# A change to a kernel

A Trainium2 kernel in raw Bass for eight cores. Each change is traced through the code before it is run; then its result is given, and at the end why.

## The inputs

From the reference program:

~~~python
kernel_name = 'mk_conv_preact_d1_conv_nchw128_cfd58e'
_drawn_inputs = setup_inputs
def setup_inputs(seed: int = 0):
    np.random.seed(seed)
    _w = jnp.asarray
    def _rec_inputs():
        import jax
        import jax.numpy as jnp
        _gk = jax.random.key(seed)
        x = -0.0003929 + 0.9999 * jax.random.normal(jax.random.fold_in(_gk, 1), (2, 128, 256, 256), jnp.float32)
        return x
    x = _rec_inputs()
    def _L0_conv_setup():
        import jax, jax.numpy as jnp
        import numpy as np
        BS = 4
        NH = 8
        DH = 32
        DIN = 128
        DOUT = 128
        H = 256
        W = 256
        B = 2
        key = jax.random.key(seed)
        k1, k2, k3 = jax.random.split(key, 3)
        x = jax.random.normal(k1, (B, DIN, H, W), jnp.float32)
        w_in = jax.random.normal(k2, (3 * NH * DH, DIN), jnp.float32) * 0.05
        b_in = jnp.full((3 * NH * DH,), 0.01, jnp.float32)
        w_out = jax.random.normal(k3, (DOUT, NH * DH), jnp.float32) * 0.05
        b_out = jnp.full((DOUT,), 0.01, jnp.float32)
        d = jnp.abs(jnp.arange(4 * BS, dtype=jnp.float32) - 2 * BS) ** 2.0
        vals = 1.0 / 16.0 * (d[:, None] + d[None, :]).reshape(-1)
        pce = jnp.tile(vals[None, :], (NH, 1)).astype(jnp.float32)
        return {'x': x, 'w_in': w_in, 'b_in': b_in, 'w_out': w_out, 'b_out': b_out, 'pce': pce}
    _L0_conv_all = _L0_conv_setup()
    _L0_conv_in = {k: v for k, v in _L0_conv_all.items() if k in ('w_in', 'b_in', 'w_out', 'b_out', 'pce', )}
    del _L0_conv_all
    return {
        "x": x,
        "L0_conv_w_in": _L0_conv_in["w_in"],
        "L0_conv_b_in": _L0_conv_in["b_in"],
        "L0_conv_w_out": _L0_conv_in["w_out"],
        "L0_conv_b_out": _L0_conv_in["b_out"],
        "L0_conv_pce": _L0_conv_in["pce"],
    }
def setup_inputs(seed=0):
    import zlib
    import numpy as np
    out = dict(_drawn_inputs(seed))
    spreads = {'L0_conv_b_in': (0.009999999776482582, 0.2), 'L0_conv_b_out': (0.009999999776482582, 0.2)}
    factors = {}
    for name, (base, spread) in spreads.items():
        noise = np.random.default_rng([zlib.crc32(name.encode()), seed]).standard_normal(out[name].shape)
        drawn = base * np.exp(spread * noise) if base else spread * noise
        out[name] = jnp.asarray(drawn.astype(out[name].dtype))
    for name, factor in factors.items():
        out[name] = (out[name] * factor).astype(out[name].dtype)
    return out
~~~

## The kernel

This version passes the check below.

~~~python
from contextlib import ExitStack
import concourse.bass as bass
from concourse import mybir
from concourse.alu_op_type import AluOpType as ALU
BATCH, CH, HEIGHT, WIDTH = 2, 128, 256, 256
HEADS, HEAD_DIM, BLOCK = 8, 32, 4
GROUP_CH = 4
EPS = 1e-5
SCALE = HEAD_DIM ** -0.5
PARTS = 128
HG = 2
HPG = HEADS // HG
HD = HEADS * HEAD_DIM
QB = BLOCK * BLOCK
WIN = 3 * BLOCK
WIN_KEYS = WIN * WIN
GROUP_Q = HPG * QB
STRIP = 2 * BLOCK
KROWS = STRIP + 2 * BLOCK
SPAN = 4 * BLOCK
QUADS = WIDTH // SPAN
PAIRS = QUADS // 2
PAIR_TOKENS = 2 * STRIP * SPAN
PAIR_BLOCKS = 2 * SPAN // BLOCK
KCOLS = WIDTH + 2 * BLOCK
WB = WIN // BLOCK
KB = KROWS // BLOCK
KCB = KCOLS // BLOCK
TILE_CB = PARTS // (KB * QB)
TILES = KCB // TILE_CB
PIECE = 2 * SPAN
PIECES = WIDTH // PIECE
PIECE_TOKENS = PIECE * STRIP
PIECE_CB = PIECE // BLOCK
BAND_B = STRIP // BLOCK
CB_KEYS = BAND_B * QB
PLAIN_ROWS, BLOCKED_ROWS = 0, 1
BLOCKED = 1.0e30
BIG = 3.0e38
CORES = 8
CORES_PER_IMAGE = CORES // BATCH
OWN_ROWS = HEIGHT // CORES_PER_IMAGE
STRIPS = OWN_ROWS // STRIP
BANDS = STRIPS + 1
ALL_PIECES = BANDS * PIECES
ALL_QUADS = STRIPS * QUADS
STAT_ROWS = 4
STAT_BUFS = 8
STAT_LOADS = HEIGHT // STAT_ROWS
STAT_PIECE = 512
STAT_PIECES = STAT_ROWS * WIDTH // STAT_PIECE
STAT_PARTS = (0, 3 * STAT_LOADS // 4, STAT_LOADS)
PT_OWN, PT_SHARED = 10, 6
WARM_UP, STAY_WARM = 40, 12
AHEAD = 3
LANES = 4
LOADED_EARLY = 4
EARLY = 2
def build(nc, x_image, x, x_own, w_in_t, b_in_c, w_out_t, b_out_c, pce, ident_d, group_avg_d, head_mask_d, edge_d, out):
    f32 = mybir.dt.float32
    f32r = mybir.dt.float32r
    ACT = mybir.ActivationFunctionType
    ctx = ExitStack()
    with ctx:
        def sb(name, shape, dtype=f32):
            return ctx.enter_context(nc.sbuf_tensor(name, shape, dtype))
        def pb(name):
            return ctx.enter_context(nc.psum_tensor(name, [PARTS, 512], f32))
        def sem(name):
            return ctx.enter_context(nc.semaphore(name))
        w_parts = sb("w_parts", [PARTS, 2, 3 * HD], f32r)
        w_out_parts = sb("w_out_parts", [PARTS, 2, HG, CH], f32r)
        b_in = sb("b_in", [PARTS, 3 * HG])
        b_out = sb("b_out", [PARTS, 1])
        ident = sb("ident", [PARTS, PARTS])
        group_avg = sb("group_avg", [PARTS, 2, PARTS])
        head_mask = sb("head_mask", [PARTS, 2])
        edge_block = sb("edge_block", [PARTS, 2])
        moments = sb("moments", [PARTS, 2, 2])
        var_eps = sb("var_eps", [PARTS, 1])
        minus_half = sb("minus_half", [PARTS, 1])
        norm = sb("norm", [PARTS, 3])
        b_all = sb("b_all", [PARTS, 3 * HG])
        bias_raw = sb("bias_raw", [PARTS, 2, WIN, WIN])
        bias_all = sb("bias_all", [PARTS, 2, 2, 3, WB, WB, QB])
        x_band = sb("x_band", [PARTS, 2, PIECES, PIECE_TOKENS])
        y_strip = sb("y_strip", [PARTS, 2, PAIRS, PAIR_TOKENS])
        xh_parts = sb("xh_parts", [PARTS, 2, 2, PIECE_TOKENS], f32r)
        k_all = sb("k_all", [PARTS, HG, KCB, KB, QB])
        q_all = sb("q_all", [PARTS, 2, HG, BAND_B, WIDTH // BLOCK, QB])
        v_stage = sb("v_stage", [PARTS, 2, 2, HD])
        v_all = sb("v_all", [PARTS, TILES, HD])
        raw_weights = v_stage[:].rearrange("p s h c -> p (s h c)")
        w_in = raw_weights[:, 0:3 * HD]
        w_out = raw_weights[:, 3 * HD:3 * HD + HG * CH].rearrange("p (g c) -> p g c", g=HG)
        stat_in = k_all[:].rearrange("p g c b k -> p (g c b k)")[:, 0:STAT_BUFS * STAT_ROWS * WIDTH].rearrange(
            "p (b n) -> p b n", b=STAT_BUFS)
        q_diag = sb("q_diag", [PARTS, 2, HG, 2, 4, 2 * QB])
        stats = q_diag[:].rearrange("p j g r i q -> p (j g r i q)")[:, 0:STAT_LOADS * STAT_PIECES * 6].rearrange(
            "p (a s) -> p a s", s=6)
        probs = sb("probs", [PARTS, 2, 2, 2, 2 * WB, KB, QB])
        minus_max = sb("minus_max", [PARTS, 2, 8])
        row_sum = sb("row_sum", [PARTS, 2, 8])
        inv_sum = sb("inv_sum", [PARTS, 2, 8])
        pt_sb = sb("pt_sb", [PARTS, 2 * PT_OWN + PT_SHARED, 2, HEADS, QB])
        o_parts = sb("o_parts", [PARTS, 2, HG, PAIR_TOKENS], f32r)
        kq_bank, v_bank, o_bank, y_bank = pb("kq_bank"), pb("v_bank"), pb("o_bank"), pb("y_bank")
        s_bank = [pb("s_bank0"), pb("s_bank1")]
        t_bank, th_bank = pb("t_bank"), pb("th_bank")
        loaded_const, bias_in, bias_swapped = sem("loaded_const"), sem("bias_in"), sem("bias_swapped")
        stat_loaded = [sem(f"stat_loaded{n}") for n in range(STAT_BUFS)]
        stat_read = sem("stat_read")
        dve_step, pool_step, tables_ready = sem("dve_step"), sem("pool_step"), sem("tables_ready")
        avg_in, avg_out, var_ready, rstd_ready = sem("avg_in"), sem("avg_out"), sem("var_ready"), sem("rstd_ready")
        mean_ready, mean_seen, bias_ready = sem("mean_ready"), sem("mean_seen"), sem("bias_ready")
        out_bias_made, out_bias_ready = sem("out_bias_made"), sem("out_bias_ready")
        cleared_pool = sem("cleared_pool")
        x_loaded = [sem(f"x_loaded{b}") for b in range(2)]
        x_piece, y_loaded, y_stored = (
            [sem(f"{name}{lane}") for lane in range(LANES)] for name in ("x_piece", "y_loaded", "y_stored"))
        xh_rounded, xh_split = sem("xh_rounded"), sem("xh_split")
        k_made, k_shifted, k_ready = sem("k_made"), sem("k_shifted"), sem("k_ready")
        q_made, q_biased, q_ready = sem("q_made"), sem("q_biased"), sem("q_ready")
        v_made, v_ready, v_shifted = sem("v_made"), sem("v_ready"), sem("v_shifted")
        v_placed = [sem("v_placed_even"), sem("v_placed_odd")]
        s_made, biased, exp_done, inverted, normed = (
            sem("s_made"), sem("biased"), sem("exp_done"), sem("inverted"), sem("normed"))
        t_made, pt_act, pt_dve = sem("t_made"), sem("pt_act"), sem("pt_dve")
        o_made, o_ready, o_split, y_made, y_ready = sem("o_made"), sem("o_ready"), sem("o_split"), sem("y_made"), sem("y_ready")
        N_CONST = 8
        N_BIAS = QB
        HALF_TILES = PIECE_CB // TILE_CB // 2
        V_MOVES = PIECE_CB // 2
        HALF = PARTS // TILE_CB
        PT_FULL, PT_LEFT, PT_RIGHT = (0, 4), (2, 6), (1, 5)
        def pt_place(J, place):
            own = J // 2 % 2 * PT_OWN
            if J % 2 == 0:
                return own + place
            return own + 8 + place if place < 2 else 2 * PT_OWN + place - 2
        PAIR_TILES = 2 * SPAN // BLOCK // TILE_CB
        V_SHIFTS = TILE_CB
        START = 64
        def at(n):
            return n + START
        def piece_number(b, k):
            return 2 * k + b if b < 2 else b * PIECES + k
        def band_and_piece(n):
            return (n % 2, n // 2) if n < 2 * PIECES else divmod(n, PIECES)
        PIECE_AT = {J: AHEAD + J for J in range(QUADS)}
        PIECE_AT |= {QUADS + 2 + 2 * m: n for m, n in enumerate(range(AHEAD + QUADS, ALL_PIECES))}
        LOAD_AT = {J - LOADED_EARLY: n for J, n in PIECE_AT.items() if n >= 2 * PIECES}
        STEPS = ALL_QUADS + 3
        def piece_seen(G, col):
            return piece_number(G + 1, min(col // PIECE, PIECES - 1))
        def q_bank(n):
            return kq_bank if n >= AHEAD else y_bank
        def slot(r, head):
            return head ^ 2 if r else head
        def window(par, i, r):
            return probs[:, par, i // 2, r, i % 2 * WB:(i % 2 + 1) * WB, r:r + WB, :].rearrange("p c b k -> p c (b k)")
        block = ctx.enter_context(nc.Block())
        @block.sync
        def _(sp):
            for produced in (*x_loaded, *x_piece, *y_loaded, *y_stored, *v_placed, v_shifted):
                sp.sem_inc(produced, START)
            def load_band(b):
                sp.dma_start(x_band[:, b], x[:, b]).then_inc(x_loaded[b], 16)
            def load_piece(n):
                b, k = band_and_piece(n)
                sp.wait_ge(xh_split, at(piece_number(b - 2, k) + 1))
                sp.wait_ge(x_piece[n % LANES], at(16 * ((n - 2 * PIECES) // LANES)))
                sp.dma_start(x_band[:, b % 2, k], x[:, b, k]).then_inc(x_piece[n % LANES], 16)
            def load_y(P):
                G, t = divmod(P, PAIRS)
                if G >= 2:
                    sp.wait_ge(y_stored[P % LANES], at(16 * ((P - 2 * PAIRS) // LANES + 1)))
                sp.wait_ge(y_loaded[P % LANES], at(16 * (P // LANES)))
                sp.dma_start(y_strip[:, G % 2, t], x_own[:, G, t]).then_inc(y_loaded[P % LANES], 16)
            def store_y(P):
                G, t = divmod(P, PAIRS)
                sp.wait_ge(y_ready, at(P + 1))
                sp.wait_ge(y_stored[P % LANES], at(16 * (P // LANES)))
                sp.dma_start(out[:, G, t], y_strip[:, G % 2, t]).then_inc(y_stored[P % LANES], 16)
            def place_v(n):
                b, k = band_and_piece(n)
                sp.wait_ge(v_ready, at(n + 1))
                sp.wait_ge(v_placed[n % 2], at(16 * V_MOVES * (n // 2)))
                if b >= 2:
                    sp.wait_ge(v_shifted, at(16 * V_SHIFTS * ((b - 2) * PAIRS + min(k + 2, PAIRS))))
                row0 = 0 if b == 0 else CB_KEYS
                for cb in range(PIECE_CB // 2):
                    tile, to = divmod(1 + k * PIECE_CB + cb, TILE_CB)
                    to = to * KB * QB + row0
                    sp.dma_start(v_all[to:to + CB_KEYS, tile:tile + HALF_TILES + 1:HALF_TILES],
                                 v_stage[cb * CB_KEYS:(cb + 1) * CB_KEYS, n % 2]).then_inc(v_placed[n % 2], 16)
            def shift_v(P):
                first = P % PAIRS * PAIR_TILES
                tiles = slice(first, first + PAIR_TILES if P % PAIRS < PAIRS - 1 else TILES)
                sp.wait_ge(o_made, at(P + 1))
                sp.wait_ge(v_shifted, at(16 * V_SHIFTS * P))
                for cb in range(TILE_CB):
                    to = cb * KB * QB
                    sp.dma_start(v_all[to:to + CB_KEYS, tiles],
                                 v_all[to + CB_KEYS:to + 2 * CB_KEYS, tiles]).then_inc(v_shifted, 16)
            consts = ((w_in, w_in_t), (w_out, w_out_t), (b_in[:], b_in_c), (b_out[:], b_out_c),
                      (ident[:], ident_d), (group_avg[:], group_avg_d), (head_mask[:], head_mask_d), (edge_block[:], edge_d))
            for n in range(STAT_LOADS):
                if n >= STAT_BUFS:
                    sp.wait_ge(stat_read, n - STAT_BUFS + 1)
                sp.dma_start(stat_in[:, n % STAT_BUFS, :], x_image[n]).then_inc(stat_loaded[n % STAT_BUFS], 16)
                if n == STAT_BUFS - 1:
                    for dst, src in consts:
                        sp.dma_start(dst, src).then_inc(loaded_const, 16)
            load_band(0)
            load_band(1)
            sp.wait_ge(cleared_pool, 2)
            for n in range(AHEAD):
                place_v(n)
            for J in range(STEPS):
                if J % 2 == 0 and 0 <= J // 2 - 2 < (STRIPS - 1) * PAIRS:
                    shift_v(J // 2 - 2)
                if J % 2 == 0 and J < ALL_QUADS:
                    load_y(J // 2)
                if J in LOAD_AT:
                    load_piece(LOAD_AT[J])
                if J in PIECE_AT:
                    place_v(PIECE_AT[J])
                if J % 2 == 1 and J >= 7:
                    store_y((J - 7) // 2)
            store_y(ALL_QUADS // 2 - 2)
            store_y(ALL_QUADS // 2 - 1)
            for lane in range(LANES):
                sp.wait_ge(y_stored[lane], at(16 * (ALL_QUADS // 2 // LANES)))
        @block.tensor
        def _(pe):
            for made in (k_made, q_made, v_made, s_made, t_made, o_made, y_made):
                pe.sem_inc(made, START)
            pe.wait_ge(loaded_const, 16 * N_CONST)
            pe.wait_ge(tables_ready, 1)
            pe.wait_ge(avg_in, 1)
            nc.tensor.matmul(o_bank[:, 0:2], group_avg[:, 0], moments[:, 0], start=True, stop=False)
            pe.wait_ge(stat_read, STAT_LOADS - 3)
            for m in range(WARM_UP):
                nc.tensor.transpose(t_bank[:, 0:PARTS], ident[:], ident[:])
            pe.wait_ge(avg_in, 2)
            nc.tensor.matmul(o_bank[:, 0:2], group_avg[:, 1], moments[:, 1], start=False, stop=True).then_inc(avg_out, 1)
            for m in range(STAY_WARM):
                nc.tensor.transpose(t_bank[:, 0:PARTS], ident[:], ident[:])
            pe.wait_ge(mean_ready, 1)
            for c in range(3 * HG):
                mm = nc.tensor.matmul(th_bank[:, c:c + 1], w_in[:, c * PARTS:(c + 1) * PARTS], norm[:, 2:3], start=True, stop=True)
            mm.then_inc(mean_seen, 1)
            PRODUCTS = ((0, 0), (0, 1), (1, 0))
            def project(bank, n, c0):
                for m, (x_part, w_part) in enumerate(PRODUCTS):
                    mm = nc.tensor.matmul(bank, w_parts[:, w_part, c0:c0 + PARTS], xh_parts[:, n % 2, x_part],
                                          start=m == 0, stop=m == len(PRODUCTS) - 1)
                return mm
            def project_k(n):
                pe.wait_ge(xh_split, at(n + 1))
                pe.wait_ge(k_ready, at(n))
                pe.wait_ge(q_biased, at(n))
                for g in range(HG):
                    mm = project(kq_bank[:, g * PIECE_TOKENS:(g + 1) * PIECE_TOKENS], n, (HG + g) * PARTS)
                mm.then_inc(k_made, 1)
            def project_q(n):
                pe.wait_ge(k_ready if n >= AHEAD else q_biased, at(n + 1 if n >= AHEAD else n))
                for g in range(HG):
                    mm = project(q_bank(n)[:, g * PIECE_TOKENS:(g + 1) * PIECE_TOKENS], n, g * PARTS)
                mm.then_inc(q_made, 1)
            def project_v(n):
                pe.wait_ge(v_ready, at(n))
                for half in range(2):
                    for m, (x_part, w_part) in enumerate(PRODUCTS):
                        mm = nc.tensor.matmul(
                            v_bank[:, half * HD:(half + 1) * HD],
                            xh_parts[:, n % 2, x_part, half * PARTS:(half + 1) * PARTS],
                            w_parts[:, w_part, 2 * HD:], start=m == 0, stop=m == len(PRODUCTS) - 1)
                mm.then_inc(v_made, 1)
            def scores(J, side):
                G, t = divmod(J, QUADS)
                if side == 0:
                    pe.wait_ge(q_ready, at(J + 1))
                    pe.wait_ge(k_ready, at(piece_seen(G, t * SPAN) + 1))
                else:
                    pe.wait_ge(k_ready, at(piece_seen(G, (t + 1) * SPAN) + 1))
                pe.wait_ge(biased, at(J * 8 + 4 * side))
                for i in (2 * side, 2 * side + 1):
                    cb = t * (SPAN // BLOCK) + i
                    to_key = WIN_KEYS * (i % 2)
                    for r in range(2):
                        for pair in range(HEADS // 2):
                            g, half = divmod(pair, 2)
                            rows = slice(half * HALF, (half + 1) * HALF)
                            to = 2 * QB * (pair ^ 1 if r else pair)
                            mm = nc.tensor.matmul(
                                s_bank[r][to:to + 2 * QB, to_key:to_key + WIN_KEYS],
                                q_diag[rows, J % 2, g, r, i],
                                k_all[rows, g, cb:cb + WB, r:r + WB, :].rearrange("p c b k -> p c (b k)"),
                                start=True, stop=True)
                mm.then_inc(s_made, 1)
            def transposes(J, pair):
                pe.wait_ge(normed, at(J * 8 + 4 * pair + 4))
                pe.wait_ge(pt_dve, at(J * 2 + pair))
                if pair == 0:
                    pe.wait_ge(out_bias_ready, 1)
                    pe.wait_ge(pt_act, at(J))
                for bank, place, cb in ((t_bank, 0, 0), (th_bank, pair, TILE_CB), (t_bank, 1, 2 * TILE_CB)):
                    keys_first = bank[:].rearrange("p (s r c) -> p s r c", s=2, r=2)
                    for r in range(2):
                        mm = nc.tensor.transpose(
                            keys_first[:, place, r],
                            probs[:, J % 2, pair, r, cb:cb + TILE_CB].rearrange("p c b k -> p (c b k)"), ident[:])
                mm.then_inc(t_made, 1)
            def weigh_v(J, g):
                G, t = divmod(J, QUADS)
                if g == 0:
                    pe.wait_ge(pt_act, at(J + 2))
                    pe.wait_ge(pt_dve, at(J * 2 + 4))
                    last = piece_seen(G, (t + 2) * SPAN)
                    for n in (last - 1, last):
                        pe.wait_ge(v_placed[n % 2], at(16 * V_MOVES * (n // 2 + 1)))
                    pe.wait_ge(o_split, at(J // 2))
                own, shared = pt_place(J, 0), pt_place(J + 1, 2)
                for m, (tile, place, i0, i1) in enumerate((
                        (2, own + 6, 2, 6), (0, own, 0, 2), (4, shared + 4, 6, 8), (1, own + 2, 0, 4), (3, shared, 4, 8))):
                    for h in range(HPG):
                        head = g * HPG + h
                        step = HEADS + slot(1, head) - head
                        p = pt_sb[:, place:place + i1 - i0].rearrange("p s r h q -> p s (r h) q")[:, :, head:head + step + 1:step]
                        o = o_bank[HEAD_DIM * h:HEAD_DIM * (h + 1), g * PAIR_TOKENS:(g + 1) * PAIR_TOKENS].rearrange(
                            "p (r i q) -> p i r q", r=2, i=PAIR_BLOCKS)
                        mm = nc.tensor.matmul(o[:, i0:i1], v_all[:, 2 * t + tile, head * HEAD_DIM:(head + 1) * HEAD_DIM], p,
                                              start=m == 0, stop=m == 4)
                if g == HG - 1:
                    mm.then_inc(o_made, 1)
            def project_out(J):
                pe.wait_ge(o_split, at(J // 2 + 1))
                pe.wait_ge(y_ready, at(J // 2))
                for m, (o_part, w_part) in enumerate(PRODUCTS):
                    for g in range(HG):
                        mm = nc.tensor.matmul(y_bank[:, 0:PAIR_TOKENS], w_out_parts[:, w_part, g], o_parts[:, o_part, g],
                                              start=m == 0 and g == 0, stop=m == len(PRODUCTS) - 1 and g == HG - 1)
                mm.then_inc(y_made, 1)
            def project_bias():
                pe.wait_ge(bias_ready, 1)
                for g in range(HG):
                    mm = nc.tensor.matmul(th_bank[:, 0:1], w_out[:, g], b_all[:, 2 * HG + g:2 * HG + g + 1],
                                          start=g == 0, stop=g == HG - 1)
                mm.then_inc(out_bias_made, 1)
            for n in range(AHEAD):
                if n == EARLY:
                    scores(0, 0)
                project_k(n)
                project_q(n)
                if n == 0:
                    project_bias()
                project_v(n)
            for J in range(STEPS):
                for side in range(2):
                    if J + side < ALL_QUADS:
                        scores(J + side, 1 - side)
                    if 0 <= J - 1 < ALL_QUADS:
                        transposes(J - 1, side)
                    if J % 2 == 1 and 0 <= J - 3 < ALL_QUADS:
                        weigh_v(J - 3, side)
                    if side == 0 and J in PIECE_AT:
                        project_k(PIECE_AT[J])
                        project_v(PIECE_AT[J])
                    if side == 1 and J in PIECE_AT:
                        project_q(PIECE_AT[J])
                if J % 2 == 0 and J >= 4:
                    project_out(J - 4)
        @block.scalar
        def _(act):
            for q in range(QB):
                ww, hh = q // BLOCK, q % BLOCK
                src = bass.AP(pce.tensor, 16 * (BLOCK - ww) + (BLOCK - hh), [[256, HEADS], [16, WIN], [1, WIN]])
                act.dma_start(bias_raw[q::QB, 0], src).then_inc(bias_in, 16)
            act.wait_ge(bias_in, 16 * N_BIAS)
            for pair in range(HEADS // 2):
                to, src = pair * 2 * QB, (pair ^ 1) * 2 * QB
                act.dma_start(bias_raw[to:to + 2 * QB, 1], bias_raw[src:src + 2 * QB, 0]).then_inc(bias_swapped, 16)
            act.wait_ge(loaded_const, 16 * N_CONST)
            for produced in (k_ready, q_biased, exp_done, pt_act, o_ready):
                act.sem_inc(produced, START)
            def keep_k(n):
                b, k = band_and_piece(n)
                act.wait_ge(k_made, at(n + 1))
                if b >= 2:
                    act.wait_ge(k_shifted, at(n - 2 * PIECES + 1))
                row0 = 0 if b == 0 else BAND_B
                for g in range(HG):
                    ins = nc.scalar.activation(
                        k_all[:, g, 1 + k * PIECE_CB:1 + (k + 1) * PIECE_CB, row0:row0 + BAND_B, :].rearrange("p c b k -> p c (b k)"),
                        kq_bank[:, g * PIECE_TOKENS:(g + 1) * PIECE_TOKENS].rearrange("p (c k) -> p c k", k=CB_KEYS),
                        ACT.Identity, bias=b_all[:, HG + g:HG + g + 1])
                ins.then_inc(k_ready, 1)
            def bias_q(n):
                b, k = band_and_piece(n)
                act.wait_ge(q_made, at(n + 1))
                for g in range(HG):
                    ins = nc.scalar.activation(
                        q_all[:, b % 2, g, :, k * PIECE_CB:(k + 1) * PIECE_CB, :],
                        q_bank(n)[:, g * PIECE_TOKENS:(g + 1) * PIECE_TOKENS].rearrange("p (c b q) -> p b c q", b=BAND_B, q=QB),
                        ACT.Identity, bias=b_all[:, g:g + 1])
                ins.then_inc(q_biased, 1)
            def exps(J, i):
                for r in range(2):
                    n = 2 * i + r
                    act.wait_ge(biased, at(J * 8 + n + 1))
                    w = window(J % 2, i, r)
                    nc.scalar.activation(w, w, ACT.Exp, bias=minus_max[:, J % 2, n:n + 1], scale=-1.0,
                                         accum_out=row_sum[:, J % 2, n:n + 1]).then_inc(exp_done, 1)
            def keep_pt_halves(J):
                act.wait_ge(t_made, at(J * 2 + 2))
                for parts, places in ((slice(0, HALF), PT_LEFT), (slice(HALF, PARTS), PT_RIGHT)):
                    first, second = (pt_place(J, place) for place in places)
                    ins = nc.scalar.activation(
                        pt_sb[parts, first:second + 1:second - first].rearrange("p s r h q -> p s (r h q)"),
                        th_bank[parts].rearrange("p (s c) -> p s c", s=2), ACT.Copy)
                ins.then_inc(pt_act, 1)
            def keep_o(P):
                act.wait_ge(o_made, at(P + 1))
                act.wait_ge(y_made, at(P))
                nc.scalar.activation(o_parts[:, 0].rearrange("p g n -> p (g n)"), o_bank[:], ACT.Copy).then_inc(o_ready, 1)
            nc.scalar.activation(row_sum[:, 0, 0:1], ident[:, 0:1], ACT.Exp)
            act.wait_ge(bias_ready, 1)
            for n in range(AHEAD):
                keep_k(n)
                bias_q(n)
            for J in range(STEPS):
                if J % 2 == 0 and J >= 4:
                    keep_o(J // 2 - 2)
                for i in range(4):
                    if J < ALL_QUADS:
                        exps(J, i)
                    if i == 3 and 0 <= J - 1 < ALL_QUADS:
                        keep_pt_halves(J - 1)
                    if i == 1 and J in PIECE_AT:
                        keep_k(PIECE_AT[J])
                if J in PIECE_AT:
                    bias_q(PIECE_AT[J])
        @block.gpsimd
        def _(pool):
            nc.gpsimd.memset(minus_half[:], -0.5).then_inc(cleared_pool, 1)
            nc.gpsimd.memset(v_all[:], 0.0).then_inc(cleared_pool, 1)
            nc.gpsimd.memset(pt_sb[:], 0.0).then_inc(cleared_pool, 1)
            pool.wait_ge(cleared_pool, 3)
            chain = [0]
            def then(ins):
                chain[0] += 1
                ins.then_inc(pool_step, 1)
                pool.wait_ge(pool_step, chain[0])
            pool.wait_ge(loaded_const, 16 * N_CONST)
            then(nc.gpsimd.tensor_copy(w_parts[:, 0], w_in))
            then(nc.gpsimd.tensor_tensor(w_parts[:, 1], w_in, w_parts[:, 0], ALU.subtract))
            then(nc.gpsimd.tensor_copy(w_out_parts[:, 0], w_out))
            then(nc.gpsimd.tensor_tensor(w_out_parts[:, 1], w_out, w_out_parts[:, 0], ALU.subtract))
            pool.wait_ge(bias_in, 16 * N_BIAS)
            pool.wait_ge(bias_swapped, 16 * HEADS // 2)
            for row in range(2):
                for blocked in range(2):
                    variant = BLOCKED_ROWS if blocked else PLAIN_ROWS
                    for col in range(3):
                        for cb in range(WB):
                            raw = bias_raw[:, row, cb * BLOCK:(cb + 1) * BLOCK, :].rearrange("p w (b h) -> p b w h", h=BLOCK)
                            then(nc.gpsimd.tensor_copy(
                                bias_all[:, row, variant, col, cb].rearrange("p b (w h) -> p b w h", h=BLOCK), raw))
                    tables = bias_all[:, row, variant]
                    edge = tables[:, 0, 0]
                    then(nc.gpsimd.tensor_scalar(edge, edge, BLOCKED, None, ALU.add))
                    edge = tables[:, 2, WB - 1]
                    then(nc.gpsimd.tensor_scalar(edge, edge, BLOCKED, None, ALU.add))
                    if blocked:
                        edge = tables[:, :, :, 0 if row == 0 else WB - 1].rearrange("p v c k -> p (v c) k")
                        then(nc.gpsimd.tensor_scalar(edge, edge, edge_block[:, row:row + 1], None, ALU.add))
            pool.sem_inc(tables_ready, 1)
            pool.wait_ge(var_ready, 1)
            nc.gpsimd.tensor_tensor(norm[:, 1:2], var_eps[:], minus_half[:], ALU.pow).then_inc(rstd_ready, 1)
            for produced in (q_ready, normed, k_shifted):
                pool.sem_inc(produced, START)
            def spread_q(J):
                G, t = divmod(J, QUADS)
                pool.wait_ge(q_biased, at(piece_seen(G, t * SPAN) + 1))
                pool.wait_ge(s_made, at(2 * (J - 1)))
                for g in range(HG):
                    for r in range(2):
                        q = q_all[:, (G + r) % 2, g, 1 - r, 4 * t:4 * (t + 1), :]
                        ins = nc.gpsimd.tensor_tensor(
                            q_diag[:, J % 2, g, r].rearrange("p i (h q) -> p h i q", h=2),
                            q.unsqueeze(1).to_broadcast([PARTS, 2, 4, QB]),
                            head_mask[:].unsqueeze(2).unsqueeze(3).to_broadcast([PARTS, 2, 4, QB]), ALU.mult)
                ins.then_inc(q_ready, 1)
            def norms(J, i):
                pool.wait_ge(inverted, at(J * 4 + i + 1))
                for r in range(2):
                    n = 2 * i + r
                    w = window(J % 2, i, r)
                    nc.gpsimd.tensor_scalar(w, w, inv_sum[:, J % 2, n:n + 1], 1.0, ALU.mult, ALU.mult).then_inc(normed, 1)
            def shift_k(n):
                b, k = band_and_piece(n)
                pool.wait_ge(s_made, at(2 * ((b - 2) * QUADS + min(2 * k + 3, QUADS))))
                cols = k_all[:, :, 1 + k * PIECE_CB:1 + (k + 1) * PIECE_CB]
                pool.wait_ge(k_ready, at(piece_number(b - 1, k) + 1))
                for g in range(HG):
                    ins = nc.gpsimd.tensor_copy(cols[:, g, :, 0:BAND_B].rearrange("p c b k -> p c (b k)"),
                                                cols[:, g, :, BAND_B:].rearrange("p c b k -> p c (b k)"))
                ins.then_inc(k_shifted, 1)
            spread_q(0)
            spread_q(1)
            for J in range(ALL_QUADS):
                norms(J, 0)
                norms(J, 1)
                n = PIECE_AT.get(J + 1, 0)
                if n >= 2 * PIECES:
                    shift_k(n)
                if J + 2 < ALL_QUADS:
                    spread_q(J + 2)
                norms(J, 2)
                norms(J, 3)
        @block.vector
        def _(dve):
            chain = [0]
            def then(ins):
                chain[0] += 1
                ins.then_inc(dve_step, 1)
                dve.wait_ge(dve_step, chain[0])
            for produced in (xh_rounded, xh_split, v_ready, biased, inverted, pt_dve, o_split, y_ready):
                dve.sem_inc(produced, START)
            nc.vector.memset(probs[:], 0.0)
            def channel_statistics(part):
                n0, n1 = STAT_PARTS[part:part + 2]
                for n in range(n0, n1):
                    buf_no = n % STAT_BUFS
                    dve.wait_ge(stat_loaded[buf_no], (n // STAT_BUFS + 1) * 16)
                    for k in range(STAT_PIECES):
                        ins = nc.vector.bn_stats(stats[:, n * STAT_PIECES + k, :],
                                                 stat_in[:, buf_no, k * STAT_PIECE:(k + 1) * STAT_PIECE])
                    ins.then_inc(stat_read, 1)
                dve.wait_ge(stat_read, n1)
                m = moments[:, part]
                then(nc.vector.bn_aggr(m, stats[:, n0 * STAT_PIECES:n1 * STAT_PIECES].rearrange("p a s -> p (a s)")))
                then(nc.vector.tensor_tensor(var_eps[:], m[:, 0:1], m[:, 0:1], ALU.mult))
                nc.vector.tensor_tensor(m[:, 1:2], m[:, 1:2], var_eps[:], ALU.add).then_inc(avg_in, 1)
            for part in range(2):
                channel_statistics(part)
            nc.vector.memset(k_all[:, :, 0].rearrange("p g b k -> p g (b k)"), 0.0)
            nc.vector.memset(k_all[:, :, KCB - 1].rearrange("p g b k -> p g (b k)"), 0.0)
            dve.wait_ge(avg_out, 1)
            avg = o_bank[:, 0:2]
            then(nc.vector.tensor_copy(norm[:, 0:1], avg[:, 0:1]))
            then(nc.vector.tensor_tensor(var_eps[:], norm[:, 0:1], norm[:, 0:1], ALU.mult))
            then(nc.vector.tensor_tensor(var_eps[:], avg[:, 1:2], var_eps[:], ALU.subtract))
            nc.vector.tensor_scalar(var_eps[:], var_eps[:], EPS, None, ALU.add).then_inc(var_ready, 1)
            dve.wait_ge(rstd_ready, 1)
            nc.vector.tensor_tensor(norm[:, 2:3], norm[:, 0:1], norm[:, 1:2], ALU.mult).then_inc(mean_ready, 1)
            def round_x(n):
                b, k = band_and_piece(n)
                if b < 2:
                    dve.wait_ge(x_loaded[b], at(16))
                else:
                    dve.wait_ge(x_piece[n % LANES], at(16 * ((n - 2 * PIECES) // LANES + 1)))
                dve.wait_ge(v_made, at(n - 1))
                dve.wait_ge(q_made, at(n - 1))
                nc.vector.tensor_scalar(xh_parts[:, n % 2, 0], x_band[:, b % 2, k], norm[:, 1:2], None,
                                        ALU.mult).then_inc(xh_rounded, 1)
            def split_x(n):
                b, k = band_and_piece(n)
                dve.wait_ge(xh_rounded, at(n + 1))
                nc.vector.scalar_tensor_tensor(out=xh_parts[:, n % 2, 1], in0=x_band[:, b % 2, k], scalar=norm[:, 1:2],
                                               in1=xh_parts[:, n % 2, 0], op0=ALU.mult, op1=ALU.subtract).then_inc(xh_split, 1)
            def keep_v(n):
                dve.wait_ge(v_made, at(n + 1))
                dve.wait_ge(v_placed[n % 2], at(16 * V_MOVES * (n // 2)))
                nc.vector.tensor_copy(v_stage[:, n % 2].rearrange("p s c -> p (s c)"), v_bank[:]).then_inc(v_ready, 1)
            def add_bias(J, i):
                G, t = divmod(J, QUADS)
                if i % 2 == 0:
                    dve.wait_ge(t_made, at(J * 2 + i // 2 - 3))
                dve.wait_ge(s_made, at(J * 2 + i // 2 + 1))
                col = 0 if t == 0 and i == 0 else 2 if t == QUADS - 1 and i == 3 else 1
                for r in range(2):
                    n = 2 * i + r
                    at_edge = (G == 0 and r == 0) or (G == STRIPS - 1 and r == 1)
                    nc.vector.tensor_tensor_reduce(
                        out=window(J % 2, i, r),
                        in0=s_bank[r][:, WIN_KEYS * (i % 2):WIN_KEYS * (i % 2 + 1)].rearrange("p (c k) -> p c k", c=WB),
                        in1=bias_all[:, r, BLOCKED_ROWS if at_edge else PLAIN_ROWS, col].rearrange("p c b k -> p c (b k)"),
                        scale=1.0, scalar=BIG, op0=ALU.add, op1=ALU.min,
                        accum_out=minus_max[:, J % 2, n:n + 1]).then_inc(biased, 1)
            def invert(J, i):
                dve.wait_ge(exp_done, at(J * 8 + 2 * i + 2))
                nc.vector.reciprocal(inv_sum[:, J % 2, 2 * i:2 * i + 2],
                                     row_sum[:, J % 2, 2 * i:2 * i + 2]).then_inc(inverted, 1)
            def keep_pt(J, pair):
                dve.wait_ge(t_made, at(J * 2 + pair + 1))
                first, second = pt_place(J, PT_FULL[pair]), pt_place(J, PT_FULL[pair] + 3)
                places = pt_sb[:, first:second + 1:second - first].rearrange("p s r h q -> p s (r h q)")
                nc.vector.tensor_copy(places, t_bank[:].rearrange("p (s c) -> p s c", s=2)).then_inc(pt_dve, 1)
            def split_o(P):
                dve.wait_ge(o_ready, at(P + 1))
                nc.vector.tensor_tensor(o_parts[:, 1].rearrange("p g n -> p (g n)"), o_bank[:],
                                        o_parts[:, 0].rearrange("p g n -> p (g n)"), ALU.subtract).then_inc(o_split, 1)
            def residual(P):
                G, t = divmod(P, PAIRS)
                dve.wait_ge(y_loaded[P % LANES], at(16 * (P // LANES + 1)))
                dve.wait_ge(y_made, at(P + 1))
                y = y_strip[:, G % 2, t]
                nc.vector.scalar_tensor_tensor(out=y, in0=y_bank[:, 0:PAIR_TOKENS], scalar=b_out[:], in1=y,
                                               op0=ALU.add, op1=ALU.add).then_inc(y_ready, 1)
            dve.wait_ge(tables_ready, 1)
            for n in range(AHEAD + 1):
                round_x(n)
                split_x(n)
                if n == 0:
                    dve.wait_ge(mean_seen, 1)
                    nc.vector.tensor_tensor(b_all[:], b_in[:], th_bank[:, 0:3 * HG], ALU.subtract).then_inc(bias_ready, 1)
                if n == 1:
                    dve.wait_ge(out_bias_made, 1)
                    nc.vector.tensor_tensor(b_out[:], b_out[:], th_bank[:, 0:1], ALU.add).then_inc(out_bias_ready, 1)
                if n > 0:
                    keep_v(n - 1)
                if n == EARLY:
                    add_bias(0, 0)
                    add_bias(0, 1)
            for J in range(STEPS):
                live = J < ALL_QUADS
                if 0 <= J - 1 < ALL_QUADS:
                    invert(J - 1, 2)
                    invert(J - 1, 3)
                if J % 2 == 1 and J >= 5:
                    residual((J - 5) // 2)
                if live:
                    add_bias(J, 2)
                    add_bias(J, 3)
                if J % 2 == 0 and J >= 4:
                    split_o(J // 2 - 2)
                if 0 <= J - 1 < ALL_QUADS:
                    keep_pt(J - 1, 0)
                if live:
                    invert(J, 0)
                    invert(J, 1)
                if J in PIECE_AT:
                    keep_v(PIECE_AT[J])
                if J + 1 < ALL_QUADS:
                    add_bias(J + 1, 0)
                    add_bias(J + 1, 1)
                if 0 <= J - 1 < ALL_QUADS:
                    keep_pt(J - 1, 1)
                if J + 1 in PIECE_AT:
                    round_x(PIECE_AT[J + 1])
                    split_x(PIECE_AT[J + 1])
            residual(ALL_QUADS // 2 - 1)
def kernel(x, L0_conv_w_in, L0_conv_b_in, L0_conv_w_out, L0_conv_b_out, L0_conv_pce):
    import numpy as np
    import concourse.bacc as bacc
    from concourse.bass_utils import run_bass_kernel_spmd
    x, w_in, b_in, w_out, b_out, pce = (
        np.asarray(a) for a in (x, L0_conv_w_in, L0_conv_b_in, L0_conv_w_out, L0_conv_b_out, L0_conv_pce))
    head_of = np.arange(PARTS) // HEAD_DIM
    group_of = np.arange(PARTS) // GROUP_CH
    shared = {
        "w_in_d": np.ascontiguousarray(w_in.T),
        "b_in_d": np.ascontiguousarray(b_in.reshape(-1, PARTS).T),
        "w_out_d": np.ascontiguousarray(w_out.T.reshape(HG, PARTS, CH).transpose(1, 0, 2)),
        "b_out_d": np.ascontiguousarray(b_out.reshape(CH, 1)),
        "pce_d": np.ascontiguousarray(pce),
        "ident_d": np.eye(PARTS, dtype=np.float32),
        "group_avg_d": np.ascontiguousarray(np.stack([
            (group_of[:, None] == group_of[None, :]).astype(np.float32) * np.float32((n1 - n0) / STAT_LOADS / GROUP_CH)
            for n0, n1 in zip(STAT_PARTS, STAT_PARTS[1:])], axis=1)),
        "head_mask_d": np.where(head_of[:, None] % 2 == np.arange(2)[None, :], np.float32(-SCALE), np.float32(0)),
    }
    padded = np.pad(x, ((0, 0), (0, 0), (BLOCK, BLOCK), (0, 0)))
    def in_bands(rows):
        blocks = rows.reshape(CH, BANDS, BAND_B, BLOCK, PIECES, PIECE_CB, BLOCK)
        return np.ascontiguousarray(blocks.transpose(0, 1, 4, 5, 2, 6, 3)).reshape(CH, BANDS, PIECES, PIECE_TOKENS)
    def in_pairs(rows):
        blocks = rows.reshape(CH, STRIPS, 2, BLOCK, PAIRS, PAIR_BLOCKS, BLOCK)
        return np.ascontiguousarray(blocks.transpose(0, 1, 4, 2, 5, 6, 3)).reshape(CH, STRIPS, PAIRS, PAIR_TOKENS)
    def in_rows(pairs):
        blocks = pairs.reshape(CH, STRIPS, PAIRS, 2, PAIR_BLOCKS, BLOCK, BLOCK)
        return blocks.transpose(0, 1, 3, 6, 2, 4, 5).reshape(CH, OWN_ROWS, WIDTH)
    arrays = []
    for core in range(CORES):
        b, part = divmod(core, CORES_PER_IMAGE)
        edges = [BLOCKED if part == 0 else 0.0, BLOCKED if part == CORES_PER_IMAGE - 1 else 0.0]
        arrays.append(shared | {
            "x_image_d": np.ascontiguousarray(
                x[b].reshape(CH, STAT_LOADS, STAT_ROWS * WIDTH).transpose(1, 0, 2)),
            "x_d": in_bands(padded[b, :, part * OWN_ROWS:(part + 1) * OWN_ROWS + 2 * BLOCK]),
            "x_own_d": in_pairs(x[b, :, part * OWN_ROWS:(part + 1) * OWN_ROWS]),
            "edge_d": np.tile(np.array(edges, np.float32), (PARTS, 1)),
        })
    nc = bacc.Bacc("TRN2", target_bir_lowering=False, num_devices=CORES)
    aps = {n: nc.dram_tensor(n, a.shape, mybir.dt.float32, kind="ExternalInput").ap() for n, a in arrays[0].items()}
    out = nc.dram_tensor("out_d", (CH, STRIPS, PAIRS, PAIR_TOKENS), mybir.dt.float32, kind="ExternalOutput").ap()
    build(nc, aps["x_image_d"], aps["x_d"], aps["x_own_d"], aps["w_in_d"], aps["b_in_d"], aps["w_out_d"], aps["b_out_d"], aps["pce_d"],
          aps["ident_d"], aps["group_avg_d"], aps["head_mask_d"], aps["edge_d"], out)
    r = run_bass_kernel_spmd(nc, arrays, core_ids=list(range(CORES)))
    parts = [in_rows(r.results[core]["out_d"]) for core in range(CORES)]
    return np.stack([np.concatenate(parts[b * CORES_PER_IMAGE:(b + 1) * CORES_PER_IMAGE], axis=1) for b in range(BATCH)])
~~~

## The check

Each version is built for the chip and then run in the instruction-level simulator with its race detector on. The run must end, and the outputs must be finite and agree with the reference within bounds. A version can fail by a data race, a semaphore race, a deadlock, NaN or inf, wrong values, a read of memory that it has not written, or a refusal by the build. The simulator fills memory that was never written with NaN and refuses most reads of bytes that still belong to an earlier tile. The race detector takes semaphore waits and drains, with what follows from them, as order. Queue order serves between TensorE's matmuls and transposes, except in the row-tile case below; on another engine it does not order a compute instruction's write after an earlier compute instruction's read, whatever the distance. It also counts as data races, when nothing orders them, two engines on one PSUM bank and 32-partition quadrant, reads included; two matmuls from different row tiles of one tiling mode into one bank and quadrant; and two Pool instructions in which different Q7 cores both read or both write the same 16 partitions, the cores being counted from each operand's start partition. A wait on an engine's compute instruction covers its earlier compute instructions. Most reads of SBUF or PSUM bytes last written under another tensor's name are refused, padding included.

## Change 1, to the kernel above

~~~diff
--- before.py
+++ after.py
@@ -155,6 +155,10 @@
             return piece_number(G + 1, min(col // PIECE, PIECES - 1))
         def q_bank(n):
             return kq_bank if n >= AHEAD else y_bank
+        def whole_tiles(J, pair):
+            return v_bank if J == ALL_QUADS - 1 and pair == 1 else t_bank
+        def halves_of(P):
+            return tuple((g, g + 1) for g in range(HG)) if P == ALL_QUADS // 2 - 1 else ((0, HG),)
         def slot(r, head):
             return head ^ 2 if r else head
         def window(par, i, r):
@@ -302,11 +306,15 @@
                 mm.then_inc(s_made, 1)
             def transposes(J, pair):
                 pe.wait_ge(normed, at(J * 8 + 4 * pair + 4))
-                pe.wait_ge(pt_dve, at(J * 2 + pair))
+                if whole_tiles(J, pair) is t_bank:
+                    pe.wait_ge(pt_dve, at(J * 2 + pair))
+                else:
+                    pe.wait_ge(v_ready, at(ALL_PIECES))
                 if pair == 0:
                     pe.wait_ge(out_bias_ready, 1)
                     pe.wait_ge(pt_act, at(J))
-                for bank, place, cb in ((t_bank, 0, 0), (th_bank, pair, TILE_CB), (t_bank, 1, 2 * TILE_CB)):
+                whole = whole_tiles(J, pair)
+                for bank, place, cb in ((whole, 0, 0), (th_bank, pair, TILE_CB), (whole, 1, 2 * TILE_CB)):
                     keys_first = bank[:].rearrange("p (s r c) -> p s r c", s=2, r=2)
                     for r in range(2):
                         mm = nc.tensor.transpose(
@@ -333,15 +341,21 @@
                             "p (r i q) -> p i r q", r=2, i=PAIR_BLOCKS)
                         mm = nc.tensor.matmul(o[:, i0:i1], v_all[:, 2 * t + tile, head * HEAD_DIM:(head + 1) * HEAD_DIM], p,
                                               start=m == 0, stop=m == 4)
-                if g == HG - 1:
+                if g + 1 in [g1 for g0, g1 in halves_of(J // 2)]:
                     mm.then_inc(o_made, 1)
             def project_out(J):
-                pe.wait_ge(o_split, at(J // 2 + 1))
-                pe.wait_ge(y_ready, at(J // 2))
-                for m, (o_part, w_part) in enumerate(PRODUCTS):
+                P = J // 2
+                last = P == ALL_QUADS // 2 - 1
+                if not last:
+                    pe.wait_ge(o_split, at(P + 1))
+                pe.wait_ge(y_ready, at(P))
+                for part, products in ((0, PRODUCTS[:2]), (1, PRODUCTS[2:])):
                     for g in range(HG):
-                        mm = nc.tensor.matmul(y_bank[:, 0:PAIR_TOKENS], w_out_parts[:, w_part, g], o_parts[:, o_part, g],
-                                              start=m == 0 and g == 0, stop=m == len(PRODUCTS) - 1 and g == HG - 1)
+                        if last:
+                            pe.wait_ge(o_split if part else o_ready, at(P + g + 1))
+                        for m, (o_part, w_part) in enumerate(products):
+                            mm = nc.tensor.matmul(y_bank[:, 0:PAIR_TOKENS], w_out_parts[:, w_part, g], o_parts[:, o_part, g],
+                                                  start=part == 0 and g == 0 and m == 0, stop=part == 1 and g == HG - 1)
                 mm.then_inc(y_made, 1)
             def project_bias():
                 pe.wait_ge(bias_ready, 1)
@@ -422,9 +436,11 @@
                         th_bank[parts].rearrange("p (s c) -> p s c", s=2), ACT.Copy)
                 ins.then_inc(pt_act, 1)
             def keep_o(P):
-                act.wait_ge(o_made, at(P + 1))
                 act.wait_ge(y_made, at(P))
-                nc.scalar.activation(o_parts[:, 0].rearrange("p g n -> p (g n)"), o_bank[:], ACT.Copy).then_inc(o_ready, 1)
+                for n, (g0, g1) in enumerate(halves_of(P)):
+                    act.wait_ge(o_made, at(P + n + 1))
+                    nc.scalar.activation(o_parts[:, 0, g0:g1].rearrange("p g n -> p (g n)"),
+                                         o_bank[:, g0 * PAIR_TOKENS:g1 * PAIR_TOKENS], ACT.Copy).then_inc(o_ready, 1)
             nc.scalar.activation(row_sum[:, 0, 0:1], ident[:, 0:1], ACT.Exp)
             act.wait_ge(bias_ready, 1)
             for n in range(AHEAD):
@@ -598,11 +614,13 @@
                 dve.wait_ge(t_made, at(J * 2 + pair + 1))
                 first, second = pt_place(J, PT_FULL[pair]), pt_place(J, PT_FULL[pair] + 3)
                 places = pt_sb[:, first:second + 1:second - first].rearrange("p s r h q -> p s (r h q)")
-                nc.vector.tensor_copy(places, t_bank[:].rearrange("p (s c) -> p s c", s=2)).then_inc(pt_dve, 1)
+                nc.vector.tensor_copy(places, whole_tiles(J, pair)[:].rearrange("p (s c) -> p s c", s=2)).then_inc(pt_dve, 1)
             def split_o(P):
-                dve.wait_ge(o_ready, at(P + 1))
-                nc.vector.tensor_tensor(o_parts[:, 1].rearrange("p g n -> p (g n)"), o_bank[:],
-                                        o_parts[:, 0].rearrange("p g n -> p (g n)"), ALU.subtract).then_inc(o_split, 1)
+                for n, (g0, g1) in enumerate(halves_of(P)):
+                    dve.wait_ge(o_ready, at(P + n + 1))
+                    nc.vector.tensor_tensor(o_parts[:, 1, g0:g1].rearrange("p g n -> p (g n)"),
+                                            o_bank[:, g0 * PAIR_TOKENS:g1 * PAIR_TOKENS],
+                                            o_parts[:, 0, g0:g1].rearrange("p g n -> p (g n)"), ALU.subtract).then_inc(o_split, 1)
             def residual(P):
                 G, t = divmod(P, PAIRS)
                 dve.wait_ge(y_loaded[P % LANES], at(16 * (P // LANES + 1)))
@@ -635,9 +653,11 @@
                 if live:
                     add_bias(J, 2)
                     add_bias(J, 3)
+                if J == ALL_QUADS:
+                    keep_pt(J - 1, 0)
                 if J % 2 == 0 and J >= 4:
                     split_o(J // 2 - 2)
-                if 0 <= J - 1 < ALL_QUADS:
+                if 0 <= J - 1 < ALL_QUADS - 1:
                     keep_pt(J - 1, 0)
                 if live:
                     invert(J, 0)
~~~

### Trace

1. The diff, in order.
- `whole_tiles` picks `v_bank` for (J=ALL_QUADS-1, pair 1), otherwise `t_bank`. `halves_of` gives two one-group halves for the last pair, otherwise one full range.
- `transposes`: the wait for that one call becomes `v_ready`, and the bank is `whole`. `th_bank` stays.
- `weigh_v`: the `o_made` increment comes per half.
- `project_out`: product order changes, and the last pair waits per group on `o_ready` and `o_split`. It touches `y_bank`, `o_parts`.
- `keep_o` and `split_o`: per-half waits, reads of `o_bank` column ranges, increments of `o_ready` and `o_split`.
- `keep_pt`: reads `whole_tiles`. In the step J=ALL_QUADS of the vector loop, `keep_pt(J - 1, 0)` moves ahead of `split_o`.

2. Numbers. OWN_ROWS = 64, STRIPS = 8, QUADS = 16, so ALL_QUADS = 128, 64 pairs, STEPS = 131. BANDS = 9 and PIECES = 8, so ALL_PIECES = 72. PAIR_TOKENS = 2*8*16 = 256. The last pair is P = 63 (J = 126): `weigh_v` runs in step 129, and `keep_o`, `split_o`, `project_out` in step 130. The special transposes are those of (127, 1), in step 128.

3. Is `v_bank` free for transposes(127, 1)? Its last users are `project_v(71)` on the PE queue and `keep_v(71)` on vector. The new wait `pe.wait_ge(v_ready, at(ALL_PIECES))` demands 72 counts above START, and `keep_v` gives one for each of n = 0..71. That read is therefore done, and no later `project_v` exists. The output fills 2 places × 2 × 128 = 512 columns, one bank, fp32 from an fp32 input. `keep_pt(127, 1)` waits for `t_made` at 256 before reading it. Closed.

4. Does losing `pt_dve` at 255 expose `th_bank` or `pt_sb`? Pair 1 writes only place 1 of `th_bank`; the previous ACT reader there was `keep_pt_halves(126)`, and pair 0's `pe.wait_ge(pt_act, at(J))` with J = 127 covers it. `keep_pt_halves(127)` waits for `t_made` at 256, after both pairs. `t_bank` is written by pair 0 and read by `keep_pt(127, 0)`, while pair 1 writes elsewhere. `weigh_v(126, 0)` still waits for `pt_dve` at 126*2+4 = 256. This holds.

5. Does moving `keep_pt(127, 0)` ahead of `split_o(62)` let it overwrite slots that `weigh_v(124)` still reads? `pt_place(127, 0)` = 10+8+0 = 18 and `pt_place(127, 3)` = 20+1 = 21. Slots 20 to 25 are the shared ones that `weigh_v(124)` reads, so slot 21 is at stake. `keep_pt(127, 0)` waits for `t_made` at 255, raised by transposes(127, 0) in PE step 128. `weigh_v(124, 1)` was issued in step 127, and matmuls complete in program order by the Trainium skill's page "TensorE: Matmul & The Clock Gate". The overwrite is ordered.

6. Could that move hang? transposes(127, 0) needs `normed` at 127*8+4, which rests on `invert(127, 0)` and `invert(127, 1)` in vector step 127; `pt_dve` at 254, from `keep_pt(126, 1)` in the same step; and `pt_act` at 127, from ACT step 127. None of these needs `split_o(62)`. `weigh_v(124)` ahead of it needs `o_split` at 62, from vector step 126. No cycle there.

7. Counts. `o_made` increments once for P = 0..62 (g+1 == 2), then twice for P = 63, giving 63, 64, 65. `keep_o(63)` waits for 64 then 65. `o_ready` reaches 64, 65 and `split_o(63)` waits on the same values. `project_out(126)` waits `o_ready` at 64 and 65, then `o_split` at 64 and 65. `shift_v` uses `o_made` only up to P = 55, so its counts stand. All waits can be met.

8. `project_out` order: part 0 takes (0,0) and (0,1) for g = 0, 1; part 1 takes (1,0). Only the first matmul has `start`, and the last has `stop`. All six products are kept, so only the summing order changes. Operands are whole [128, 256] groups of `o_parts`, written by ACT (part 0) and vector (part 1) before the waits pass. `y_bank` is guarded by `y_ready` at P and read only after `y_made`. Correct.

9. Is `o_bank` safe when ACT begins on the first half? `pb` makes [128, 512] fp32: 2 KiB per partition, exactly one bank. Group 0 is columns 0..255 and group 1 columns 256..511, all 128 partitions of both. In PE step 129 the calls `scores` and `transposes` are skipped (129 and 128 fail the `< ALL_QUADS` tests), so `weigh_v(126, 0)` is followed by `weigh_v(126, 1)`. The waits of `weigh_v` stand under `if g == 0:`, so group 1 has none. Group 0's last matmul raises `o_made` to 64.

10. ACT in step 130 enters `keep_o(63)`: `act.wait_ge(y_made, at(P))` wants 63, given by `project_out(124)` in PE step 128, before either half. Then `act.wait_ge(o_made, at(64))` passes when group 0 ends. ACT then reads `o_bank[:, 0:256]` while PE issues its 5 × 4 = 20 group-1 matmuls into `o_bank` columns 256..511. Does anything hold ACT back? ACT's last other wait before that read is `keep_pt_halves(127)` on `t_made` at 256, in step 128, which precedes `weigh_v(126)` in PE order. Nothing names the end of group 1. PE writes and ACT reads meet in the same bank and all four quadrants, on disjoint columns. The page "PSUM — Partial Sum Buffer" says that disjoint columns of one bank × quadrant still collide, and the check counts this as a data race.

11. Is there a second pair? Vector's first `split_o(63)` read waits only for `o_ready` at 64, so it reads `o_bank[:, 0:256]` while ACT's second `activation` waits only for `o_made` at 65 and reads columns 256..511. Nothing orders these two reads of one bank. Vector's first read is also unordered with PE's group-1 writes. Every earlier pair takes `((0, HG),)` and keeps the full chain `o_made`, `o_ready`, `o_split`.

12. Weighing. Steps 3 to 8 give no hang, lost product, unwritten read or illegal operand. Steps 9 to 11 give unordered accesses to `o_bank` by PE, ACT and vector in the last pair; the missing order is in the code itself, on every schedule. The forecast is a reported data race on the PSUM bank `o_bank`, ahead of any value comparison.

Verdict before the run: it fails with a data race (chance of passing: 4 in 100).

### Result

The version failed with a data race.

~~~text
PsumBankConflict: PSUM bank conflict (core 0): Activation READ(o_bank) and the earlier PE WRITE(o_bank) both use PSUM bank 2, partitions 0-31, and nothing orders them: the earlier instruction is PE instruction #9921 and engine Activation is only synchronized with PE instructions through #9908.
Prior Instruction I-13602 :  PE Matmult out=[dt.float32@o_bank_set+256:[[512, 32], [16, 4], [128, 2], [1, 16]]] in=[dt.float32@pt_sb_set+3136:[[6656, 128], [256, 4], [160, 2], [1, 16]], dt.float32@v_all_set+7552:[[8448, 128], [1, 32]]] start_tensor_calc=False stop_tensor_calc=False tile_size=(128, 32) tile_position=(0, 0) 
Current Instruction I-16763 : ACT Activation wait:S[o_made]>=128 out=[dt.float32r@o_parts_set:[[1024, 128], [1, 256]]] in=[dt.float32@o_bank_set:[[512, 128], [1, 256]], 0, 1, 0] func=ActivationFunctionType.Copy  update:S[o_ready]++1
~~~

## Trying a fix

Step 10 found this: PE #9921 is the 13th group-1 matmul after #9908, writing `o_bank` from column 256, while `S[o_made]>=128`, at(64), covers only group 0. Step 11's readers share the slip. The last group 1 needs another bank; `v_bank` is free once `pt_dve` reaches at(256).

~~~diff
--- before.py
+++ after.py
@@ -160,4 +160,6 @@
         def halves_of(P):
             return tuple((g, g + 1) for g in range(HG)) if P == ALL_QUADS // 2 - 1 else ((0, HG),)
+        def sums_bank(P, g):
+            return v_bank if P == ALL_QUADS // 2 - 1 and g == 1 else o_bank
         def slot(r, head):
             return head ^ 2 if r else head
@@ -338,5 +340,5 @@
                         step = HEADS + slot(1, head) - head
                         p = pt_sb[:, place:place + i1 - i0].rearrange("p s r h q -> p s (r h) q")[:, :, head:head + step + 1:step]
-                        o = o_bank[HEAD_DIM * h:HEAD_DIM * (h + 1), g * PAIR_TOKENS:(g + 1) * PAIR_TOKENS].rearrange(
+                        o = sums_bank(J // 2, g)[HEAD_DIM * h:HEAD_DIM * (h + 1), g * PAIR_TOKENS:(g + 1) * PAIR_TOKENS].rearrange(
                             "p (r i q) -> p i r q", r=2, i=PAIR_BLOCKS)
                         mm = nc.tensor.matmul(o[:, i0:i1], v_all[:, 2 * t + tile, head * HEAD_DIM:(head + 1) * HEAD_DIM], p,
@@ -441,5 +443,5 @@
                     act.wait_ge(o_made, at(P + n + 1))
                     nc.scalar.activation(o_parts[:, 0, g0:g1].rearrange("p g n -> p (g n)"),
-                                         o_bank[:, g0 * PAIR_TOKENS:g1 * PAIR_TOKENS], ACT.Copy).then_inc(o_ready, 1)
+                                         sums_bank(P, g0)[:, g0 * PAIR_TOKENS:g1 * PAIR_TOKENS], ACT.Copy).then_inc(o_ready, 1)
             nc.scalar.activation(row_sum[:, 0, 0:1], ident[:, 0:1], ACT.Exp)
             act.wait_ge(bias_ready, 1)
@@ -620,5 +622,5 @@
                     dve.wait_ge(o_ready, at(P + n + 1))
                     nc.vector.tensor_tensor(o_parts[:, 1, g0:g1].rearrange("p g n -> p (g n)"),
-                                            o_bank[:, g0 * PAIR_TOKENS:g1 * PAIR_TOKENS],
+                                            sums_bank(P, g0)[:, g0 * PAIR_TOKENS:g1 * PAIR_TOKENS],
                                             o_parts[:, 0, g0:g1].rearrange("p g n -> p (g n)"), ALU.subtract).then_inc(o_split, 1)
             def residual(P):
~~~

ACT and vector read group 0 in `o_bank` while group 1 has `v_bank`. Before group 0, PE waits for `pt_dve` at 256, so `keep_pt(127, 1)` has read `v_bank`; the first matmul's `start` clears its old bits. ACT and vector reads of group 1 follow `o_made` at 65 and `o_ready` at 65. No count or PSUM total changes. The remaining risk is a fault elsewhere in the change that the first one hid; none is visible in the waits. Chance of passing: 91 in 100.

The patched version passed the check.

The pass confirms that giving group 1 of the last pair `v_bank`, in writer and both readers, leaves no reported conflict; the patched version was not run on a chip. The patch cures the fault: a reader and a writer that nothing orders now use different banks. It adds no wait, and keeps the early `o_made` and the per-half reads. No hunk was tested alone. The old bits of `v_bank` are not cleared by one matmul: each head's first matmul clears them in its own quadrant.

## Why change 1 failed

Two engines whose accesses nothing orders conflict by PSUM bank and 32-partition quadrant, reads included, by the check and the Trainium skill's page "PSUM — Partial Sum Buffer"; the page adds that disjoint columns do not help. Before change 1, `o_made` came once for each pair, after both groups, and `split_o` followed `keep_o`'s only read. On a chip an overlap raises `PSUM_COLLISION` and mostly gives readers wrong data, by that page (not run).

The trace in hindsight. The forecast was right. Steps 9 and 10 decided it, and both hold: one bank, and `o_made` at 64 already after group 0. The message shows the pair of step 10.

Step 11's conflicts, vector's first read against ACT's second read and against PE's group-1 writes, follow from the code but were not reported. The patched version lacks them, since the two halves lie in different banks. Its pass also shows no fault in the simulator from the moved `keep_pt`, the `v_bank` reuse in `transposes` or the reordered products of steps 3 to 8.

To carry over. When a change signals a consumer after part of a PSUM tile, check whether the producer's remaining writes, or another engine's reads, fall in the same bank and quadrant with no wait ordering them; disjoint columns do not separate them.
